# A change to a kernel

A Trainium2 kernel in raw Bass for eight cores. Each change is traced through the code before it is run; then its result is given, and at the end why.

## The inputs

From the reference program:

~~~python
kernel_name = 'mk_prb_d1_jaxref_1024_c22093'
def setup_inputs(seed: int = 0):
    np.random.seed(seed)
    _w = jnp.asarray
    def _L0_attn_setup():
        import jax, jax.numpy as jnp
        import numpy as np
        BSZ, T, DM, N = (8, 4096, 1024, 64)
        LN_EPS = 1e-05
        key = jax.random.key(seed)
        ks = jax.random.split(key, 7)
        return {'x': jax.random.normal(ks[0], (BSZ, T, DM), jnp.float32), 'log_A': jax.random.normal(ks[1], (DM, N), jnp.float32) * 0.01 - 4.0, 'B_param': jax.random.normal(ks[2], (DM, N), jnp.float32) * 0.01, 'C_param': jax.random.normal(ks[3], (DM, N), jnp.float32) * 0.01, 'D_param': jnp.ones((DM,), jnp.float32), 'log_dt': jax.random.normal(ks[4], (DM,), jnp.float32) * 0.01 - 4.0, 'ln_gamma': jnp.ones((DM,), jnp.float32), 'ln_beta': jnp.zeros((DM,), jnp.float32), 'W_out': jax.random.normal(ks[5], (DM, DM), jnp.float32) / np.sqrt(DM).astype(np.float32), 'b_out': jnp.zeros((DM,), jnp.float32)}
    _L0_attn_in = _L0_attn_setup()
    def _L0_ffn_setup():
        import jax, jax.numpy as jnp
        import numpy as np
        EMB = 1024
        FF = 4 * EMB
        def _ternary(w):
            scale = jnp.maximum(jnp.mean(jnp.abs(w)), 1e-08)
            w_t = jnp.clip(jnp.round(w / scale), -1.0, 1.0)
            return w + jax.lax.stop_gradient(w_t - w)
        key = jax.random.key(seed)
        kx, k1, k2, kb1, kb2 = jax.random.split(key, 5)
        x = jax.random.normal(kx, (4, 2048, EMB), dtype=jnp.float32)
        lim1 = 1.0 / np.sqrt(EMB)
        lim2 = 1.0 / np.sqrt(FF)
        W1 = jax.random.uniform(k1, (FF, EMB), jnp.float32, -lim1, lim1)
        b1 = jax.random.uniform(kb1, (FF,), jnp.float32, -lim1, lim1)
        W2 = jax.random.uniform(k2, (EMB, FF), jnp.float32, -lim2, lim2)
        b2 = jax.random.uniform(kb2, (EMB,), jnp.float32, -lim2, lim2)
        return {'x': x, 'W1': W1, 'b1': b1, 'W2': W2, 'b2': b2}
    _L0_ffn_in = _L0_ffn_setup()
    _d = {
        "L0_attn_x": _L0_attn_in["x"],
        "L0_attn_log_A": _L0_attn_in["log_A"],
        "L0_attn_B_param": _L0_attn_in["B_param"],
        "L0_attn_C_param": _L0_attn_in["C_param"],
        "L0_attn_D_param": _L0_attn_in["D_param"],
        "L0_attn_log_dt": _L0_attn_in["log_dt"],
        "L0_attn_ln_gamma": _L0_attn_in["ln_gamma"],
        "L0_attn_ln_beta": _L0_attn_in["ln_beta"],
        "L0_attn_W_out": _L0_attn_in["W_out"],
        "L0_attn_b_out": _L0_attn_in["b_out"],
        "L0_ffn_W1": _L0_ffn_in["W1"],
        "L0_ffn_b1": _L0_ffn_in["b1"],
        "L0_ffn_W2": _L0_ffn_in["W2"],
        "L0_ffn_b2": _L0_ffn_in["b2"],
    }
    _x0 = _d["L0_attn_x"]
    _d["L0_attn_x"] = jax.random.normal(jax.random.fold_in(jax.random.key(seed), 1), (8, 2048, 1024), dtype=_x0.dtype)
    del _x0
    return _d
~~~

## The kernel

This version passes the check below. Parts that the changes do not touch are left out, as marked.

~~~python
import math
import numpy as np
from contextlib import ExitStack
import concourse.bass as bass
import concourse.mybir as mybir
from concourse.bass_utils import run_bass_kernel_spmd
F32 = mybir.dt.float32
BF16 = mybir.dt.bfloat16
FP8 = mybir.dt.float8e4
U8 = mybir.dt.uint8
U32 = mybir.dt.uint32
AF = mybir.ActivationFunctionType
ALU = mybir.AluOpType
AX = mybir.AxisListType
T, D, NS, L, M, FF = 2048, 1024, 64, 128, 16, 4096
NU = 4
KX = 5
NKX = KX + 1
PAIRS = [(k, j) for k in range(NKX) for j in range(k + 1)]
NR = len(PAIRS)
NV = NR + NKX + 1
RW = 64
LAM0 = math.exp(-8.0)
TSn = 2048.0
EPS = 1e-5
NB, BT, NF, NP = 4, 512, 32, 16
ONE8, MINUS8 = 56.0, 184.0
NRES = 7
W1_ORDER = [7, 8, 9, 0, 10, 11, 1, 12, 13, 2, 14, 3, 4, 15, 5, 6]
W1_RANK = {p: i for i, p in enumerate(W1_ORDER)}
STREAM_SLOT = {7: 2, 8: 1, 9: 0, 10: 2, 11: 1, 12: 0, 13: 1, 14: 0, 15: 0}
STREAM_PREV = {10: 7, 11: 8, 12: 9, 13: 11, 14: 12, 15: 14}
STREAM_USE = {p: sum(1 for q in STREAM_SLOT if q < p and STREAM_SLOT[q] == STREAM_SLOT[p])
              for p in STREAM_SLOT}
NMR = 2 * NKX
CW = (NKX + 1) * NMR
RWID = 3 * 512 + 3 * 128
K_ORDER = [0, 1, NU] + list(range(2, NU))
BC_ORDER = [NU] + list(range(NU))
CUTS = [slice(0, 512), slice(512, 1024)]
RES_ORDER = [0, 1, 2, 3] + [e for q in range(2, M // 2) for e in (2 * q + 1, 2 * q)]
PRODUCTS = ["m1", "m5", "m2", "m6", "m3", "m4", "m7"]
NQ = M // 2
N_TOT2 = 74
W2_ORDER = list(range(3, NP)) + [0, 1, 2]
# ... lines 46 to 83 left out
def build_nc():
    nc = bass.Bass("TRN2", target_bir_lowering=False)
    def din(name, shape):
        return nc.dram_tensor(name, shape, F32, kind="ExternalInput")
# ... lines 88 to 102 left out
    out_t = nc.dram_tensor("out", [T, D], F32, kind="ExternalOutput")
    scr_yw = nc.dram_tensor("scr_yw", [T, D], F32)
    cur = [16512]
    def place(size):
        at = cur[0]
        cur[0] = at + (size + 31) // 32 * 32
        assert cur[0] <= 229344, cur[0]
        return at
    def at(name, cols, dt, offset):
        return nc.alloc_sbuf_tensor_at(name, [128, cols], dt, offset=offset)
# ... lines 113 to 136 left out
    p2 = [at("p2_0", 2048, F32, a_XT), at("p2_1", 2048, F32, a_R),
          at("p2_2", 2048, F32, a_XT + 8192)]
# ... lines 139 to 146 left out
    S = at("S", 8 * NR, F32, a_H1 + 30720)
# ... lines 148 to 151 left out
    PF = at("PF", (NU + 1) * 128, F32, a_H2 + 28672)
    wv = [at("wv0", M * 128, BF16, a_H2 + 24576), at("wv1", M * 128, BF16, a_R)]
    PP = [at(f"PP{i}", (NU + 1) * 128, BF16, a_R + 4096 + 1280 * i) for i in range(2)]
# ... lines 155 to 173 left out
    bs = [at("bs0", 16 * 512, FP8, a_XT + 16384), at("bs1", 16 * 512, FP8, a_XT),
          at("bs2", 16 * 512, FP8, a_XT + 8192)]
    fold = [at(f"fold{i}", 512, F32, a_XT + 28672 + 2048 * i) for i in range(2)]
    as_ = [at("as0", 16 * 128, BF16, a_R), at("as1", 16 * 128, BF16, a_R + 4096),
           at("as2", 16 * 128, BF16, a_XT + 24576)]
    w2h = w2q8.ap().rearrange("p (i j n d) -> p j n i d", i=16, j=2, n=2, d=512)
    h0t = h[0].ap().rearrange("p (k i j t) -> p k j i t", k=4, i=16, j=2, t=128)
    def h_block(e, f):
        b, tk = e // 4, e % 4
        if b == 0:
            return h[0][:, tk * 4096 + f * 128:tk * 4096 + (f + 1) * 128]
        return h[b][:, f * BT + tk * 128:f * BT + (tk + 1) * 128]
    def h_half(e, j):
        b, tk = e // 4, e % 4
        if b == 0:
            return h0t[:, tk, j, :, :]
        return h[b].ap().rearrange("p (i j k t) -> p k j i t", i=16, j=2, k=4, t=128)[:, tk, j, :, :]
    def halves_of(t_, width):
        return t_.ap().rearrange("p (i d) -> p i d", d=width)
    def a_sum_at(q):
        if q == 0:
            return [halves_of(t_, 128) for t_ in as_]
        return [halves_of(as_[2], 128), h_half(1, 0), h_half(1, 1)]
    def slot_of(e):
        return e % 4
    def slot_use(e):
        return e // 4 + 1
    mb = [at(f"mb{i}", 2048, U8, a_MB + 2048 * i) for i in range(2)]
# ... lines 202 to 204 left out
    def small(name, cols, dt=F32):
        return at(name, cols, dt, place(cols * (2 if dt == BF16 else 4)))
# ... lines 207 to 228 left out
    pX = nc.alloc_psum_tensor("pX", [128, 1024], F32)
    pQ = nc.alloc_psum_tensor("pQ", [128, 1024], F32)
    pY = nc.alloc_psum_tensor("pY", [128, 1024], F32)
    pW = nc.alloc_psum_tensor("pW", [128, 1024], F32)
# ... lines 233 to 238 left out
    def sem(name):
        return st.enter_context(nc.semaphore(name))
    def quad_banks(q):
        t0, t1 = (pW, pX) if q % 2 == 1 else (pQ, pY)
        return {"a": t0[:, 0:512], "b": t0[:, 512:1024],
                "c": t1[:, 0:512], "d": t1[:, 512:1024]}
    def products_done(q, name):
        return 7 * q + PRODUCTS.index(name) + 1
    def bc_row(t, off, n=128, width=D):
        return bass.AP(t, off, [[0, n], [1, width]])
    with st:
# ... lines 250 to 306 left out
        s_copy = sem("s_copy")
        s_xs = sem("s_xs")
        d_acc = [sem(f"d_acc{i}") for i in range(4)]
        s_fold = sem("s_fold")
        s_q1 = sem("s_q1")
        s_q2 = sem("s_q2")
        s_mm1 = sem("s_mm1")
        s_gelu = sem("s_gelu")
        s_mm2 = sem("s_mm2")
        s_ep = sem("s_ep")
        s_bias = sem("s_bias")
        s_bs = sem("s_bs")
        s_as = sem("s_as")
        s_part = sem("s_part")
        with nc.Block() as blk:
            @blk.sync
            def _(sy):
# ... lines 324 to 330 left out
                def load_x(c):
                    sy.wait_ge(s_xn, c - 3)
                    sy.dma_start(gx[c % 4][:, :],
                                 x_in.ap()[c * 128:(c + 1) * 128, :]).then_inc(d_xl[c % 4], 16)
                def load_w1_sum(p):
# ... lines 336 to 343 left out
                    else:
                        sl = STREAM_SLOT[p]
                        if p in STREAM_PREV:
                            sy.wait_ge(s_ab1, W1_RANK[STREAM_PREV[p]] + 1)
                        sy.dma_start(rw[sl][:, :], src).then_inc(d_rw[sl], 16)
                load_x(4)
                load_x(5)
# ... lines 351 to 371 left out
                def load_w2_sum(i):
                    if i < 4:
                        sy.wait_ge(s_q1, 3 + i + 1)
                    else:
                        sy.wait_ge(s_ab2, i - 3)
                    sy.dma_start(kr[i % 4][:, :],
                                 w2_in.ap()[W2_ORDER[i], :, :]).then_inc(d_kr[i % 4], 16)
                def load_w2(n):
                    if n == 0:
                        sy.wait_ge(s_mm1, NF)
                    elif n == 1:
                        sy.wait_ge(s_ssm, M)
                    elif n == 2:
                        sy.wait_ge(s_mm1, 2 * NF)
                    else:
                        sy.wait_ge(s_q2, n + 1)
                    sy.dma_start(p2[n % 3][:, :], w2_in.ap()[3 + n, :, :]).then_inc(d_p2[n % 3], 16)
                for n in (0, 1, 3, 4, 2, 5, 6, 7, 8):
                    load_w1_again(n)
# ... lines 391 to 394 left out
                for n in range(2, NP - 3):
                    load_w2(n)
                sy.wait_ge(s_q2, NP)
                sy.dma_start(bo_bc[:, :], bc_row(bout, 0)).then_inc(d_bias, 16)
                sy.dma_start(b2_bc[:, :], bc_row(b2, 0)).then_inc(d_bias, 16)
                def load_xr(e):
                    i = slot_of(e)
                    sy.dma_start(xr[i][:, :],
                                 x_in.ap()[e * 128:(e + 1) * 128, :]).then_inc(d_xy[i], 16)
                def store(e):
                    i = slot_of(e)
                    sy.dma_start(out_t.ap()[e * 128:(e + 1) * 128, :],
                                 xr[i][:, :]).then_inc(d_out[i], 16)
                def wait_store(e):
                    sy.wait_ge(d_out[slot_of(e)], 16 * slot_use(e))
                sy.wait_ge(s_bias, 1)
                sy.wait_ge(s_mm2, products_done(0, "m1"))
                load_xr(0)
                sy.wait_ge(s_mm2, products_done(0, "m5"))
                load_xr(1)
                sy.wait_ge(s_mm2, products_done(0, "m7"))
                load_xr(2)
                load_xr(3)
                for q in range(NQ - 1):
                    sy.wait_ge(s_ep, 4 * q + 3)
                    store(2 * q + 1)
                    sy.wait_ge(s_ep, 4 * q + 4)
                    store(2 * q)
                    if q + 2 < NQ:
                        wait_store(2 * q + 1)
                        load_xr(2 * q + 5)
                        wait_store(2 * q)
                        load_xr(2 * q + 4)
                sl = slice((M - 2) * 128, (M - 1) * 128)
                i = slot_of(M - 2)
                sy.wait_ge(s_ep, 4 * NQ - 3)
                sy.dma_start(out_t.ap()[sl, 512:1024], xr[i][:, 512:1024]).then_inc(d_out[i], 16)
                sy.wait_ge(s_ep, 4 * NQ - 1)
                store(M - 1)
                sy.wait_ge(s_ep, 4 * NQ)
                sy.dma_start(out_t.ap()[sl, 0:512], xr[i][:, 0:512]).then_inc(d_out[i], 16)
                for e in range(M - 4, M):
                    sy.wait_ge(d_out[slot_of(e)],
                               16 * (slot_use(e) + (1 if e == M - 2 else 0)))
            @blk.gpsimd
            def _(gp):
                gp.memset(wv[0][:, :], 0.0)
                gp.memset(wv[1][:, :], 0.0)
                gp.memset(Va[0][:, :], 0.0)
                gp.memset(Va[1][:, :], 0.0).then_inc(s_zero, 1)
                gp.dma_start(cID[:, :], cID_in.ap()).then_inc(d_cid, 16)
                gp.dma_start(sel8[0:2 * NU, :], cS_in.ap()).then_inc(d_sel, 16)
                gp.dma_start(cQ[:, :], cQ_in.ap()).then_inc(d_tab, 16)
                gp.dma_start(PF[:, :], cP_in.ap()).then_inc(d_tab, 16)
                gp.wait_ge(s_zero, 1)
                gp.dma_start(wv[0][0:NV, :], cWE_in.ap()).then_inc(d_we, 16)
                gp.dma_start(wv[1][RW:RW + NV, :], cWE_in.ap()).then_inc(d_we, 16)
                gp.wait_ge(d_x[1], 16)
                for q in range(4):
                    gp.dma_start(woT[:, q * 2048:(q + 1) * 2048],
                                 wo_in.ap()[q, :, :]).then_inc(d_wo[q // 2], 16)
                def store_yw(i):
                    gp.wait_ge(s_yWev, i + 1)
                    gp.dma_start(scr_yw.ap()[i * 128:(i + 1) * 128, :],
                                 yws[i % 2][:, :]).then_inc(d_yw[i % 2], 16)
                for i in range(M):
                    store_yw(i)
                for i in range(2):
                    gp.wait_ge(d_yw[i], 16 * 8)
                def add_projection(e):
                    i = slot_of(e)
                    gp.wait_ge(s_xs, RES_ORDER.index(e) + 1)
                    gp.dma_start(xr[i][:, :], scr_yw.ap()[e * 128:(e + 1) * 128, :],
                                 accum_op=ALU.add).then_inc(d_acc[i], 16)
                for q in range(NQ):
                    add_projection(RES_ORDER[2 * q])
                    add_projection(RES_ORDER[2 * q + 1])
            @blk.scalar
            def _(ac):
                ac.dma_start(gh[0:2 * NU, :], bass.AP(rows_in, 512, [[0, NU], [RWID, 2], [1, 512]])
# ... lines 475 to 485 left out
                def gm_evict(i):
                    k = BC_ORDER[i]
                    ac.wait_ge(s_bc, i + 1)
                    ps = pW if i % 2 == 0 else pY
                    ac.activation(gm[k][:, :], ps[:, :], AF.Copy, bias=0.0,
                                  scale=1.0).then_inc(s_gm, 1)
                def sqrt1(g):
                    ac.wait_ge(s_var, g + 1)
                    ac.activation(sd.ap().unsqueeze(2)[:, 2 * g:2 * g + 2, :],
                                  mv3[:, 2 * g:2 * g + 2, 1:2], AF.Sqrt,
                                  bias=cst[:, 2:3]).then_inc(s_sq1, 1)
                def sqrt2(g):
                    ac.wait_ge(s_rs, g + 1)
                    ac.activation(sd2[:, 2 * g:2 * g + 2], y2[:, 2 * g:2 * g + 2], AF.Sqrt,
                                  bias=cst[:, 2:3]).then_inc(s_sq2, 1)
                def normalise(c):
                    ac.wait_ge(s_rs, c // 2 + 1)
                    if c >= 4:
                        ac.wait_ge(s_Q, c - 3)
                    ac.activation(xn[c % 4][:, :], gx[c % 4][:, :], AF.Identity,
                                  bias=sb[:, c:c + 1],
                                  scale=rstd[:, c:c + 1]).then_inc(s_xn, 1)
                def xT_evict(c):
                    ac.wait_ge(s_T, c + 1)
                    if c == 8:
                        ac.wait_ge(s_ab1, W1_RANK[10] + 1)
                    if c == 12:
                        ac.wait_ge(s_ab1, W1_RANK[13] + 1)
                    ac.activation(xT[:, c * 1024:(c + 1) * 1024], xbank[c % 2],
                                  AF.Copy, bias=0.0, scale=1.0).then_inc(s_xTev, 1)
                def VT_evict(c):
                    ac.wait_ge(s_vtr, c + 1)
                    if c >= 2:
                        ac.wait_ge(s_ssm, c - 1)
                    ac.activation(VTs[c % 2][:, :], vbank[:, 0:512], AF.Copy,
                                  bias=0.0, scale=1.0).then_inc(s_vt, 1)
# ... lines 522 to 538 left out
                def yT_evict(i):
                    ac.wait_ge(s_ssm, i + 1)
                    if i >= 2:
                        ac.wait_ge(s_wout, i - 1)
                    ac.activation(yT[i % 2][:, :], pY[:, :], AF.Copy,
                                  bias=0.0, scale=1.0).then_inc(s_yTev, 1)
                def yW_evict(i):
                    ac.wait_ge(s_wout, i + 1)
                    if i >= 2:
                        ac.wait_ge(d_yw[i % 2], 16 * (i // 2))
                    ac.activation(yws[i % 2][:, :], pO[i][:, :], AF.Copy,
                                  bias=0.0, scale=1.0).then_inc(s_yWev, 1)
# ... lines 551 to 598 left out
                def gelu(b, f):
                    n = b * NF + f
                    ac.wait_ge(s_mm1, n + 1)
                    if b == 0:
                        dst = h0t[:, :, f % 2, f // 2, :]
                        src = pA[n % 8].rearrange("p (k t) -> p k t", k=4)
                    else:
                        dst = h[b][:, f * BT:(f + 1) * BT]
                        src = pA[n % 8]
                    ac.activation(dst, src, AF.Gelu,
                                  bias=b1s[:, f:f + 1]).then_inc(s_gelu, 1)
                def abs2(i):
                    ac.wait_ge(d_kr[i % 4], 16 * (i // 4 + 2))
                    if i < 13:
                        dst = kr[i % 4]
                    else:
                        ac.wait_ge(s_ab2, i)
                        dst = junk
                    ac.activation(dst[:, :], kr[i % 4][:, :], AF.Abs,
                                  accum_out=ab2[:, i:i + 1]).then_inc(s_ab2, 1)
# ... lines 619 to 622 left out
                        if done < NP and b * NF + f == 24 + 3 * done:
                            abs2(done)
                            done += 1
                def copy_partial(q, i, name, bank):
                    ac.wait_ge(s_mm2, products_done(q, name))
                    ac.activation(fold[i][:, :], quad_banks(q)[bank], AF.Copy, bias=0.0,
                                  scale=1.0).then_inc(s_copy, 1)
                def scale_residual(e):
                    i = slot_of(e)
                    ac.wait_ge(d_xy[i], 16 * slot_use(e))
                    ac.activation(xr[i][:, :], xr[i][:, :], AF.Identity, bias=sb[:, e:e + 1],
                                  scale=sa[:, e:e + 1]).then_inc(s_xs, 1)
                for q in range(NQ):
                    if q == 1:
                        scale_residual(2)
                        scale_residual(3)
                    if q >= 1:
                        ac.wait_ge(s_fold, q)
                    copy_partial(q, 0, "m5", "a")
                    copy_partial(q, 1, "m2", "b")
                    if q == 0:
                        scale_residual(0)
                        scale_residual(1)
                    elif q + 1 < NQ:
                        scale_residual(2 * q + 3)
                        scale_residual(2 * q + 2)
            @blk.vector
            def _(dv):
                dv.memset(cst[:, 0:1], 0.0)
# ... lines 652 to 657 left out
                def stats(c):
                    if c < 4:
                        dv.wait_ge(d_x[c], 16)
                    else:
                        dv.wait_ge(d_xl[c % 4], 16 * (c // 4))
                    dv.bn_stats(bns[:, c * 12:c * 12 + 6], gx[c % 4][:, 0:512])
                    dv.bn_stats(bns[:, c * 12 + 6:c * 12 + 12], gx[c % 4][:, 512:1024])
                def aggregate(g):
                    dv.bn_aggr(mv[:, 4 * g:4 * g + 2], bns[:, 24 * g:24 * g + 12])
                    dv.bn_aggr(mv[:, 4 * g + 2:4 * g + 4],
                               bns[:, 24 * g + 12:24 * g + 24]).then_inc(s_var, 1)
                def stats_pair(g):
                    stats(2 * g)
                    stats(2 * g + 1)
                    dv.drain()
                    aggregate(g)
# ... lines 674 to 687 left out
                def finish_pair2(g):
                    cs = slice(2 * g, 2 * g + 2)
                    dv.wait_ge(s_sq2, g + 1)
                    dv.reciprocal(rstd2[:, cs], sd2[:, cs])
                    dv.drain()
                def power(k):
                    dv.tensor_tensor(wk[k][:, :], wk[k - 1][:, :], lG[:, :],
                                     ALU.mult).then_inc(s_w, 1)
# ... lines 696 to 742 left out
                def make_V(c):
                    dv.wait_ge(s_Q, c)
                    if c == 1:
                        dv.tensor_copy(S3[:, :, :], q3).then_inc(s_S, 1)
                    else:
                        dv.tensor_tensor(S3[:, :, :], S3[:, :, :], q3, ALU.add).then_inc(s_S, 1)
                    dv.drain()
                    if c >= 2:
                        dv.wait_ge(s_vtr, c - 1)
                    dv.tensor_tensor(v3[c % 2][:, :, 0:NR], S3[:, :, :], m3[:, :, :],
                                     ALU.mult).then_inc(s_vm, 1)
# ... lines 754 to 796 left out
                def set_threshold(src, o):
                    dv.tensor_scalar(thr[:, o:o + 1], src, 1.0 / (FF * D), 1e-8,
                                     ALU.mult, ALU.max)
                    dv.drain()
                    dv.tensor_scalar(thr[:, o + 1:o + 2], thr[:, o:o + 1], 0.5, None, ALU.mult)
                    dv.tensor_scalar(thr[:, o + 2:o + 3], thr[:, o:o + 1], -0.5, None, ALU.mult)
                    dv.drain()
                def quant(src, dst8, dstw, p, o, done):
                    cs = slice(p * 2048, (p + 1) * 2048)
                    ws = slice(p * 512, (p + 1) * 512)
                    dv.tensor_scalar(mb[p % 2][:, :], src[:, :], thr[:, o + 2:o + 3], MINUS8,
                                     ALU.is_lt, ALU.mult)
                    dv.tensor_scalar(dst8[:, cs], src[:, :], thr[:, o + 1:o + 2], ONE8,
                                     ALU.is_gt, ALU.mult)
                    dv.drain()
                    dv.tensor_tensor(dstw[:, ws], dstw[:, ws], mbw[p % 2],
                                     ALU.bitwise_or).then_inc(done, 1)
                dv.wait_ge(s_ab1, NP)
                dv.tensor_reduce(tot[:, 0:1], ab1[:, :], AX.X, ALU.add).then_inc(s_tot1, 1)
                dv.wait_ge(s_sc, 1)
                set_threshold(pQ[:, 0:1], 0)
                for p in range(NP):
# ... lines 819 to 826 left out
                    quant(src, w1qu, w1qw, p, 0, s_q1)
                dv.wait_ge(s_ab2, NP)
                dv.tensor_reduce(tot[:, 1:2], ab2[:, :], AX.X, ALU.add).then_inc(s_tot2, 1)
                dv.wait_ge(s_sc, 2)
                dv.tensor_copy(tot[:, 2:3], pA[(N_TOT2 + 4) % 8][:, 0:1]).then_inc(s_thr2, 1)
                dv.drain()
                set_threshold(tot[:, 2:3], 4)
                for p in range(NP):
# ... lines 835 to 840 left out
                    quant(src, w2qu, w2qw, p, 4, s_q2)
                def b_sum(dst, in0, in1, op, part, parts):
                    c = 16 // parts
                    cs = slice(part * c, (part + 1) * c)
                    return dv.tensor_tensor(dst[:, cs, :], in0[:, cs, :], in1[:, cs, :], op, saturate=False)
                bs3 = [halves_of(bs[i], 512) for i in range(3)]
                def prep(e):
                    i = slot_of(e)
                    dv.wait_ge(d_acc[i], 16 * slot_use(e))
                    dv.tensor_tensor(xr[i][:, :], xr[i][:, :], bo_bc[:, :], ALU.add)
                def a_sum_1(q):
                    dv.tensor_tensor(a_sum_at(q)[0], h_half(2 * q, 0), h_half(2 * q + 1, 1),
                                     ALU.add).then_inc(s_as, 1)
                def a_sum_2(q):
                    dv.tensor_tensor(a_sum_at(q)[1], h_half(2 * q, 0), h_half(2 * q, 1),
                                     ALU.add).then_inc(s_as, 1)
                def a_sum_3(q):
                    dv.tensor_tensor(a_sum_at(q)[2], h_half(2 * q + 1, 0), h_half(2 * q + 1, 1),
                                     ALU.add).then_inc(s_as, 1)
                def a_differences(q):
                    dv.tensor_tensor(h_half(2 * q + 1, 0), h_half(2 * q + 1, 0),
                                     h_half(2 * q, 0), ALU.subtract).then_inc(s_as, 1)
                    dv.tensor_tensor(h_half(2 * q, 1), h_half(2 * q, 1),
                                     h_half(2 * q + 1, 1), ALU.subtract).then_inc(s_as, 1)
                def quad(q):
                    i1, i2 = slot_of(2 * q), slot_of(2 * q + 1)
                    lo, hi = CUTS
                    bank = quad_banks(q)
                    x11, x12 = xr[i1][:, lo], xr[i1][:, hi]
                    x21, x22 = xr[i2][:, lo], xr[i2][:, hi]
                    dv.wait_ge(s_copy, 2 * q + 2)
                    dv.tensor_tensor(fold[0][:, :], fold[0][:, :], fold[1][:, :], ALU.add)
                    dv.drain()
                    dv.tensor_tensor(fold[1][:, :], bank["c"], fold[0][:, :],
                                     ALU.subtract).then_inc(s_part, 1)
                    if q + 1 < NQ:
                        a_sum_1(q + 1)
                        if q == 0:
                            dv.wait_ge(s_mm2, products_done(0, "m6"))
                        a_sum_2(q + 1)
                        if q > 0:
                            a_sum_3(q + 1)
                            a_differences(q + 1)
                    prep(2 * q)
                    prep(2 * q + 1)
                    dv.drain()
                    dv.tensor_tensor(x11, x11, fold[0][:, :], ALU.subtract)
                    dv.tensor_tensor(x22, x22, fold[1][:, :], ALU.add).then_inc(s_fold, 1)
                    dv.drain()
                    dv.wait_ge(s_mm2, products_done(q, "m3"))
                    dv.tensor_tensor(x12, x12, bank["a"], ALU.add).then_inc(s_ep, 1)
                    dv.tensor_tensor(x22, x22, bank["a"], ALU.add)
                    dv.drain()
                    dv.tensor_tensor(x22, x22, bank["d"], ALU.add).then_inc(s_ep, 1)
                    dv.wait_ge(s_mm2, products_done(q, "m4"))
                    if q == 0:
                        a_sum_3(1)
                        a_differences(1)
                    dv.tensor_tensor(x21, x21, bank["b"], ALU.add).then_inc(s_ep, 1)
                    dv.tensor_tensor(x11, x11, bank["b"], ALU.add)
                    dv.drain()
                    dv.wait_ge(s_mm2, products_done(q, "m7"))
                    dv.tensor_tensor(x11, x11, bank["c"], ALU.add).then_inc(s_ep, 1)
                dv.drain()
                dv.wait_ge(s_mm1, 3 * NF)
                b_sum(bs3[0], w2h[:, 0, 0, :, :], w2h[:, 1, 1, :, :], ALU.add, 0,
                      1).then_inc(s_bs, 1)
                dv.wait_ge(d_bias, 32)
                dv.tensor_tensor(bo_bc[:, :], bo_bc[:, :], b2_bc[:, :], ALU.add).then_inc(s_bias, 1)
                b_sum(bs3[1], w2h[:, 0, 0, :, :], w2h[:, 0, 1, :, :], ALU.add, 0,
                      1).then_inc(s_bs, 1)
                b_sum(bs3[2], w2h[:, 1, 0, :, :], w2h[:, 1, 1, :, :], ALU.add, 0,
                      1).then_inc(s_bs, 1)
                dv.drain()
                a_sum_1(0)
                a_sum_2(0)
                b_sum(w2h[:, 0, 1, :, :], w2h[:, 0, 1, :, :], w2h[:, 1, 1, :, :], ALU.subtract,
                      0, 1).then_inc(s_bs, 1)
                dv.wait_ge(s_mm1, 4 * NF)
                a_sum_3(0)
                a_differences(0)
                b_sum(w2h[:, 1, 0, :, :], w2h[:, 1, 0, :, :], w2h[:, 0, 0, :, :], ALU.subtract,
                      0, 1).then_inc(s_bs, 1)
                for q in range(NQ):
                    quad(q)
            @blk.tensor
            def _(te):
                def bc_pair(ps, k):
                    for hf in range(2):
                        r = 2 * k + hf
                        inst = te.matmul(ps[:, hf * 512:(hf + 1) * 512],
                                         sel8[0:2 * NU, r * 128:(r + 1) * 128], mrg[0:2 * NU, :],
                                         start=True, stop=True)
                    inst.then_inc(s_bc, 1)
                def transpose_x(c):
                    te.wait_ge(s_xn, c + 1)
                    if c >= 2:
                        te.wait_ge(s_xTev, c - 1)
                    for b in range(8):
                        inst = te.transpose(xbank[c % 2][:, b * 128:(b + 1) * 128],
                                            xn[c % 4][:, b * 128:(b + 1) * 128], cID[:, :])
                    inst.then_inc(s_T, 1)
                def chunk_Q(c):
                    te.wait_ge(s_u, c + 1)
                    if c >= 1:
                        te.wait_ge(s_S, c)
                    for b in range(8):
                        inst = te.matmul(pQ[:, b * NR:(b + 1) * NR],
                                         xn[c % 4][:, b * 128:(b + 1) * 128], cQs[c % 2][:, :],
                                         start=True, stop=True)
                    inst.then_inc(s_Q, 1)
                def transpose_V(c):
                    te.wait_ge(s_vm, c + 1)
                    if c >= 1:
                        te.wait_ge(s_vt, c)
                    for i in range(4):
                        inst = te.transpose(vbank[:, i * 128:(i + 1) * 128],
                                            Va[c % 2][:, i * 128:(i + 1) * 128], cID[:, :])
                    inst.then_inc(s_vtr, 1)
                def ssm_local(c):
                    te.wait_ge(s_u, c + 1)
                    if c >= 1:
                        te.wait_ge(s_yTev, c)
                    for hb in range(2):
                        for k in K_ORDER:
                            for b in range(4 * hb, 4 * hb + 4):
                                bs = slice(b * 128, (b + 1) * 128)
                                te.matmul(pY[:, bs], u[c % 2][k][:, bs],
                                          PP[c % 2][:, k * 128:(k + 1) * 128],
                                          start=(k == 0 and b == 4 * hb), stop=False)
                def ssm_state(c):
                    te.wait_ge(s_vt, c + 1)
                    for b in range(8):
                        inst = te.matmul(pY[:, b * 128:(b + 1) * 128],
                                         VTs[c % 2][:, (b // 2) * 128:(b // 2 + 1) * 128],
                                         wv[b % 2][:, c * 128:(c + 1) * 128],
                                         start=False, stop=(b % 4 == 3))
                    inst.then_inc(s_ssm, 1)
# ... lines 979 to 1003 left out
                def moment(k):
                    te.wait_ge(s_w, k + 1)
                    inst = te.matmul(pQ[0:NMR, 512:1024], cC[:, k * NMR:(k + 1) * NMR],
                                     wk[k][:, :], start=(k == 0), stop=(k == NKX - 1))
                    if k == NKX - 1:
                        inst.then_inc(s_mrow, 1)
                def moment_columns():
                    te.wait_ge(s_mev, 1)
                    mom = pQ[:, 0:8 * NKX].rearrange("p (k h j) -> p j k h", h=2, j=4)
                    for j in range(4):
                        inst = te.matmul(mom[:, j, :, :], mrow[0:NMR, j * 128:(j + 1) * 128],
                                         cC[0:NMR, NKX * NMR:CW], start=True, stop=True)
                    inst.then_inc(s_mom, 1)
# ... lines 1017 to 1059 left out
                te.matmul(pQ[:, 0:1], onesf[:, :], tot[:, 0:1],
                          start=True, stop=True).then_inc(s_sc, 1)
                wout(M - 1)
                def mm1(b, f):
                    n = b * NF + f
                    if b == 0:
                        te.wait_ge(s_q1, f // 2 + 1)
                    if n == 1:
                        te.wait_ge(s_vt, M)
                    if n == 2:
                        te.wait_ge(s_yTev, M)
                    if n == 4:
                        te.wait_ge(s_yWev, M - 1)
                    if n == 6:
                        te.wait_ge(s_yWev, M)
                    if n >= 8:
                        te.wait_ge(s_gelu, n - 7)
                    if n == N_TOT2:
                        te.wait_ge(s_gelu, n - 3)
                        te.wait_ge(s_tot2, 1)
                        te.matmul(pA[(n + 4) % 8][:, 0:1], onesf[:, :], tot[:, 1:2],
                                  start=True, stop=True).then_inc(s_sc, 1)
                    if n == N_TOT2 + 4:
                        te.wait_ge(s_thr2, 1)
                    x3 = xT[:, b * 4096:(b + 1) * 4096].rearrange("p (c k t) -> p k c t", c=4, k=8)
                    for k in range(8):
                        inst = te.matmul(pA[n % 8],
                                         w1q8[:, f * 1024 + k * 128:f * 1024 + (k + 1) * 128],
                                         x3[:, k, :, :], start=(k == 0), stop=(k == 7))
                    inst.then_inc(s_mm1, 1)
                def product(ps, a, b, onto=False):
                    for i in range(16):
                        inst = te.matmul(ps, a[:, i, :], b[:, i, :],
                                         start=(i == 0 and not onto), stop=(i == 15),
                                         skip_group_check=onto)
                    inst.then_inc(s_mm2, 1)
                def quad(q):
                    bank = quad_banks(q)
                    t1, t2 = 2 * q, 2 * q + 1
                    n_as = 5 * q
                    a_sum = a_sum_at(q)
                    if q == 0:
                        te.wait_ge(s_gelu, 3 * NF + 28)
                    elif q == 1:
                        te.wait_ge(s_gelu, NB * NF)
                    else:
                        te.wait_ge(s_ep, 4 * (q - 1))
                    if q == 0:
                        te.wait_ge(s_bs, 3)
                    te.wait_ge(s_as, n_as + 1)
                    product(bank["c"], a_sum[0], halves_of(bs[0], 512))
                    te.wait_ge(s_as, n_as + 2)
                    product(bank["a"], a_sum[1], w2h[:, 1, 1, :, :])
                    te.wait_ge(s_as, n_as + 3)
                    product(bank["b"], a_sum[2], w2h[:, 0, 0, :, :])
                    te.wait_ge(s_as, n_as + 4)
                    product(bank["d"], h_half(t2, 0), halves_of(bs[1], 512))
                    te.wait_ge(s_copy, 2 * q + 1)
                    if q == 0:
                        te.wait_ge(s_bs, 4)
                    product(bank["a"], h_half(t1, 0), w2h[:, 0, 1, :, :], onto=True)
                    te.wait_ge(s_copy, 2 * q + 2)
                    if q == 0:
                        te.wait_ge(s_bs, 5)
                    product(bank["b"], h_half(t2, 1), w2h[:, 1, 0, :, :], onto=True)
                    te.wait_ge(s_as, n_as + 5)
                    te.wait_ge(s_part, q + 1)
                    product(bank["c"], h_half(t1, 1), halves_of(bs[2], 512), onto=True)
                for b in range(NB):
                    for f in range(NF):
                        mm1(b, f)
# ... lines 1131 to 1137 left out
    def halves(a):
        return a.reshape(2, 512, NS).transpose(0, 2, 1).reshape(128, 512)
    def cols(a):
        return a.reshape(8, 128).T
# ... lines 1142 to 1176 left out
~~~

## The check

Each version is built for the chip and then run in the instruction-level simulator with its race detector on. The run must end, and the outputs must be finite and agree with the reference within bounds. A version can fail by a data race, a semaphore race, a deadlock, NaN or inf, wrong values, a read of memory that it has not written, or a refusal by the build. The simulator fills memory that was never written with NaN and refuses most reads of bytes that still belong to an earlier tile.

## Change 1, to the kernel above

~~~diff
--- before.py
+++ after.py
@@ -38,8 +38,7 @@
 K_ORDER = [0, 1, NU] + list(range(2, NU))
 BC_ORDER = [NU] + list(range(NU))
 CUTS = [slice(0, 512), slice(512, 1024)]
-RES_ORDER = [0, 1, 2, 3] + [e for q in range(2, M // 2) for e in (2 * q + 1, 2 * q)]
-PRODUCTS = ["m1", "m5", "m2", "m6", "m3", "m4", "m7"]
+PRODUCTS = ["p1", "p5", "p6", "p2", "p7", "p3", "p4"]
 NQ = M // 2
 N_TOT2 = 74
 W2_ORDER = list(range(3, NP)) + [0, 1, 2]
@@ -193,7 +192,7 @@
     def a_sum_at(q):
         if q == 0:
             return [halves_of(t_, 128) for t_ in as_]
-        return [halves_of(as_[2], 128), h_half(1, 0), h_half(1, 1)]
+        return [h_half(1, 0), halves_of(as_[2], 128), h_half(1, 1)]
     def slot_of(e):
         return e % 4
     def slot_use(e):
@@ -316,8 +315,9 @@
         s_ep = sem("s_ep")
         s_bias = sem("s_bias")
         s_bs = sem("s_bs")
-        s_as = sem("s_as")
-        s_part = sem("s_part")
+        s_a1, s_a2, s_a3, s_a4 = (sem(f"s_a{i}") for i in range(1, 5))
+        s_u4 = sem("s_u4")
+        s_u7 = sem("s_u7")
         with nc.Block() as blk:
             @blk.sync
             def _(sy):
@@ -408,34 +408,36 @@
                 def wait_store(e):
                     sy.wait_ge(d_out[slot_of(e)], 16 * slot_use(e))
                 sy.wait_ge(s_bias, 1)
-                sy.wait_ge(s_mm2, products_done(0, "m1"))
+                sy.wait_ge(s_mm2, products_done(0, "p5"))
+                sy.wait_ge(s_a2, 1)
                 load_xr(0)
-                sy.wait_ge(s_mm2, products_done(0, "m5"))
+                sy.wait_ge(s_mm2, products_done(0, "p6"))
+                sy.wait_ge(s_a4, 1)
                 load_xr(1)
-                sy.wait_ge(s_mm2, products_done(0, "m7"))
+                sy.wait_ge(s_mm2, products_done(0, "p2"))
                 load_xr(2)
                 load_xr(3)
                 for q in range(NQ - 1):
                     sy.wait_ge(s_ep, 4 * q + 3)
+                    store(2 * q)
+                    sy.wait_ge(s_ep, 4 * q + 4)
                     store(2 * q + 1)
-                    sy.wait_ge(s_ep, 4 * q + 4)
-                    store(2 * q)
                     if q + 2 < NQ:
+                        wait_store(2 * q)
+                        load_xr(2 * q + 4)
                         wait_store(2 * q + 1)
                         load_xr(2 * q + 5)
-                        wait_store(2 * q)
-                        load_xr(2 * q + 4)
-                sl = slice((M - 2) * 128, (M - 1) * 128)
-                i = slot_of(M - 2)
-                sy.wait_ge(s_ep, 4 * NQ - 3)
+                sl = slice((M - 1) * 128, M * 128)
+                i = slot_of(M - 1)
+                sy.wait_ge(s_ep, 4 * NQ - 2)
                 sy.dma_start(out_t.ap()[sl, 512:1024], xr[i][:, 512:1024]).then_inc(d_out[i], 16)
                 sy.wait_ge(s_ep, 4 * NQ - 1)
-                store(M - 1)
+                store(M - 2)
                 sy.wait_ge(s_ep, 4 * NQ)
                 sy.dma_start(out_t.ap()[sl, 0:512], xr[i][:, 0:512]).then_inc(d_out[i], 16)
                 for e in range(M - 4, M):
                     sy.wait_ge(d_out[slot_of(e)],
-                               16 * (slot_use(e) + (1 if e == M - 2 else 0)))
+                               16 * (slot_use(e) + (1 if e == M - 1 else 0)))
             @blk.gpsimd
             def _(gp):
                 gp.memset(wv[0][:, :], 0.0)
@@ -463,12 +465,11 @@
                     gp.wait_ge(d_yw[i], 16 * 8)
                 def add_projection(e):
                     i = slot_of(e)
-                    gp.wait_ge(s_xs, RES_ORDER.index(e) + 1)
+                    gp.wait_ge(s_xs, e + 1)
                     gp.dma_start(xr[i][:, :], scr_yw.ap()[e * 128:(e + 1) * 128, :],
                                  accum_op=ALU.add).then_inc(d_acc[i], 16)
-                for q in range(NQ):
-                    add_projection(RES_ORDER[2 * q])
-                    add_projection(RES_ORDER[2 * q + 1])
+                for e in range(M):
+                    add_projection(e)
             @blk.scalar
             def _(ac):
                 ac.dma_start(gh[0:2 * NU, :], bass.AP(rows_in, 512, [[0, NU], [RWID, 2], [1, 512]])
@@ -623,9 +624,11 @@
                         if done < NP and b * NF + f == 24 + 3 * done:
                             abs2(done)
                             done += 1
-                def copy_partial(q, i, name, bank):
-                    ac.wait_ge(s_mm2, products_done(q, name))
-                    ac.activation(fold[i][:, :], quad_banks(q)[bank], AF.Copy, bias=0.0,
+                def copy_p1_of(q):
+                    ac.wait_ge(s_mm2, products_done(q, "p1"))
+                    if q >= 1:
+                        ac.wait_ge(s_fold, q)
+                    ac.activation(fold[0][:, :], quad_banks(q)["a"], AF.Copy, bias=0.0,
                                   scale=1.0).then_inc(s_copy, 1)
                 def scale_residual(e):
                     i = slot_of(e)
@@ -633,19 +636,15 @@
                     ac.activation(xr[i][:, :], xr[i][:, :], AF.Identity, bias=sb[:, e:e + 1],
                                   scale=sa[:, e:e + 1]).then_inc(s_xs, 1)
                 for q in range(NQ):
-                    if q == 1:
-                        scale_residual(2)
-                        scale_residual(3)
-                    if q >= 1:
-                        ac.wait_ge(s_fold, q)
-                    copy_partial(q, 0, "m5", "a")
-                    copy_partial(q, 1, "m2", "b")
+                    copy_p1_of(q)
                     if q == 0:
                         scale_residual(0)
                         scale_residual(1)
+                        scale_residual(2)
+                        scale_residual(3)
                     elif q + 1 < NQ:
+                        scale_residual(2 * q + 2)
                         scale_residual(2 * q + 3)
-                        scale_residual(2 * q + 2)
             @blk.vector
             def _(dv):
                 dv.memset(cst[:, 0:1], 0.0)
@@ -849,78 +848,83 @@
                     dv.wait_ge(d_acc[i], 16 * slot_use(e))
                     dv.tensor_tensor(xr[i][:, :], xr[i][:, :], bo_bc[:, :], ALU.add)
                 def a_sum_1(q):
-                    dv.tensor_tensor(a_sum_at(q)[0], h_half(2 * q, 0), h_half(2 * q + 1, 1),
-                                     ALU.add).then_inc(s_as, 1)
+                    dv.tensor_tensor(a_sum_at(q)[0], h_half(2 * q + 1, 0), h_half(2 * q + 1, 1),
+                                     ALU.add).then_inc(s_a1, 1)
                 def a_sum_2(q):
-                    dv.tensor_tensor(a_sum_at(q)[1], h_half(2 * q, 0), h_half(2 * q, 1),
-                                     ALU.add).then_inc(s_as, 1)
+                    dv.drain()
+                    dv.tensor_tensor(a_sum_at(q)[1], a_sum_at(q)[0], h_half(2 * q, 0),
+                                     ALU.subtract).then_inc(s_a2, 1)
                 def a_sum_3(q):
-                    dv.tensor_tensor(a_sum_at(q)[2], h_half(2 * q + 1, 0), h_half(2 * q + 1, 1),
-                                     ALU.add).then_inc(s_as, 1)
-                def a_differences(q):
-                    dv.tensor_tensor(h_half(2 * q + 1, 0), h_half(2 * q + 1, 0),
-                                     h_half(2 * q, 0), ALU.subtract).then_inc(s_as, 1)
-                    dv.tensor_tensor(h_half(2 * q, 1), h_half(2 * q, 1),
-                                     h_half(2 * q + 1, 1), ALU.subtract).then_inc(s_as, 1)
+                    dv.tensor_tensor(h_half(2 * q + 1, 0), h_half(2 * q, 0), h_half(2 * q + 1, 0),
+                                     ALU.subtract).then_inc(s_a3, 1)
+                def a_sum_4(q):
+                    dv.drain()
+                    dv.tensor_tensor(a_sum_at(q)[2], h_half(2 * q, 1), a_sum_at(q)[1],
+                                     ALU.subtract).then_inc(s_a4, 1)
                 def quad(q):
                     i1, i2 = slot_of(2 * q), slot_of(2 * q + 1)
                     lo, hi = CUTS
                     bank = quad_banks(q)
                     x11, x12 = xr[i1][:, lo], xr[i1][:, hi]
                     x21, x22 = xr[i2][:, lo], xr[i2][:, hi]
-                    dv.wait_ge(s_copy, 2 * q + 2)
-                    dv.tensor_tensor(fold[0][:, :], fold[0][:, :], fold[1][:, :], ALU.add)
-                    dv.drain()
-                    dv.tensor_tensor(fold[1][:, :], bank["c"], fold[0][:, :],
-                                     ALU.subtract).then_inc(s_part, 1)
-                    if q + 1 < NQ:
+                    def residual():
+                        prep(2 * q)
+                        prep(2 * q + 1)
+                        dv.drain()
+                        dv.tensor_tensor(x21, x21, fold[0][:, :], ALU.add)
+                        dv.tensor_tensor(x12, x12, fold[0][:, :], ALU.add).then_inc(s_fold, 1)
+                        dv.wait_ge(s_mm2, products_done(q, "p2"))
+                        dv.tensor_tensor(x11, x11, bank["a"], ALU.add).then_inc(s_ep, 1)
+                    dv.wait_ge(s_copy, q + 1)
+                    dv.wait_ge(s_mm2, products_done(q, "p6"))
+                    dv.tensor_tensor(fold[0][:, :], fold[0][:, :], bank["b"], ALU.add)
+                    dv.drain()
+                    dv.tensor_tensor(fold[1][:, :], fold[0][:, :], bank["d"],
+                                     ALU.add).then_inc(s_u4, 1)
+                    if 0 < q < NQ - 1:
                         a_sum_1(q + 1)
-                        if q == 0:
-                            dv.wait_ge(s_mm2, products_done(0, "m6"))
                         a_sum_2(q + 1)
-                        if q > 0:
-                            a_sum_3(q + 1)
-                            a_differences(q + 1)
-                    prep(2 * q)
-                    prep(2 * q + 1)
-                    dv.drain()
-                    dv.tensor_tensor(x11, x11, fold[0][:, :], ALU.subtract)
-                    dv.tensor_tensor(x22, x22, fold[1][:, :], ALU.add).then_inc(s_fold, 1)
-                    dv.drain()
-                    dv.wait_ge(s_mm2, products_done(q, "m3"))
-                    dv.tensor_tensor(x12, x12, bank["a"], ALU.add).then_inc(s_ep, 1)
-                    dv.tensor_tensor(x22, x22, bank["a"], ALU.add)
-                    dv.drain()
-                    dv.tensor_tensor(x22, x22, bank["d"], ALU.add).then_inc(s_ep, 1)
-                    dv.wait_ge(s_mm2, products_done(q, "m4"))
+                        a_sum_3(q + 1)
+                    if q in (0, NQ - 1):
+                        residual()
+                    dv.drain()
+                    dv.wait_ge(s_mm2, products_done(q, "p7"))
+                    dv.tensor_tensor(fold[1][:, :], fold[1][:, :], bank["c"],
+                                     ALU.add).then_inc(s_u7, 1)
                     if q == 0:
+                        a_sum_1(1)
+                        dv.drain()
                         a_sum_3(1)
-                        a_differences(1)
-                    dv.tensor_tensor(x21, x21, bank["b"], ALU.add).then_inc(s_ep, 1)
-                    dv.tensor_tensor(x11, x11, bank["b"], ALU.add)
-                    dv.drain()
-                    dv.wait_ge(s_mm2, products_done(q, "m7"))
-                    dv.tensor_tensor(x11, x11, bank["c"], ALU.add).then_inc(s_ep, 1)
+                    if 0 < q < NQ - 1:
+                        residual()
+                    dv.drain()
+                    dv.tensor_tensor(x22, x22, fold[1][:, :], ALU.add).then_inc(s_ep, 1)
+                    dv.wait_ge(s_mm2, products_done(q, "p3"))
+                    if q == 0:
+                        a_sum_2(1)
+                    dv.tensor_tensor(x12, x12, bank["d"], ALU.add).then_inc(s_ep, 1)
+                    if 0 < q < NQ - 1:
+                        a_sum_4(q + 1)
+                    dv.wait_ge(s_mm2, products_done(q, "p4"))
+                    dv.tensor_tensor(x21, x21, bank["c"], ALU.add).then_inc(s_ep, 1)
+                    if q == 0:
+                        a_sum_4(1)
                 dv.drain()
                 dv.wait_ge(s_mm1, 3 * NF)
-                b_sum(bs3[0], w2h[:, 0, 0, :, :], w2h[:, 1, 1, :, :], ALU.add, 0,
+                b_sum(bs3[0], w2h[:, 0, 1, :, :], w2h[:, 0, 0, :, :], ALU.subtract, 0,
                       1).then_inc(s_bs, 1)
                 dv.wait_ge(d_bias, 32)
                 dv.tensor_tensor(bo_bc[:, :], bo_bc[:, :], b2_bc[:, :], ALU.add).then_inc(s_bias, 1)
-                b_sum(bs3[1], w2h[:, 0, 0, :, :], w2h[:, 0, 1, :, :], ALU.add, 0,
-                      1).then_inc(s_bs, 1)
-                b_sum(bs3[2], w2h[:, 1, 0, :, :], w2h[:, 1, 1, :, :], ALU.add, 0,
-                      1).then_inc(s_bs, 1)
                 dv.drain()
                 a_sum_1(0)
                 a_sum_2(0)
-                b_sum(w2h[:, 0, 1, :, :], w2h[:, 0, 1, :, :], w2h[:, 1, 1, :, :], ALU.subtract,
+                a_sum_3(0)
+                b_sum(bs3[1], w2h[:, 1, 1, :, :], bs3[0], ALU.subtract, 0, 1).then_inc(s_bs, 1)
+                b_sum(w2h[:, 0, 1, :, :], w2h[:, 1, 1, :, :], w2h[:, 0, 1, :, :], ALU.subtract,
                       0, 1).then_inc(s_bs, 1)
                 dv.wait_ge(s_mm1, 4 * NF)
-                a_sum_3(0)
-                a_differences(0)
-                b_sum(w2h[:, 1, 0, :, :], w2h[:, 1, 0, :, :], w2h[:, 0, 0, :, :], ALU.subtract,
-                      0, 1).then_inc(s_bs, 1)
+                a_sum_4(0)
+                b_sum(bs3[2], w2h[:, 1, 0, :, :], bs3[1], ALU.subtract, 0, 1).then_inc(s_bs, 1)
                 for q in range(NQ):
                     quad(q)
             @blk.tensor
@@ -1096,35 +1100,36 @@
                 def quad(q):
                     bank = quad_banks(q)
                     t1, t2 = 2 * q, 2 * q + 1
-                    n_as = 5 * q
                     a_sum = a_sum_at(q)
                     if q == 0:
                         te.wait_ge(s_gelu, 3 * NF + 28)
+                        te.wait_ge(s_q2, NP)
                     elif q == 1:
                         te.wait_ge(s_gelu, NB * NF)
                     else:
                         te.wait_ge(s_ep, 4 * (q - 1))
+                    product(bank["a"], h_half(t1, 0), w2h[:, 0, 0, :, :])
+                    if q == 0:
+                        te.wait_ge(s_bs, 1)
+                    te.wait_ge(s_a1, q + 1)
+                    product(bank["d"], a_sum[0], halves_of(bs[0], 512))
+                    if q == 0:
+                        te.wait_ge(s_bs, 2)
+                    te.wait_ge(s_a2, q + 1)
+                    product(bank["b"], a_sum[1], halves_of(bs[1], 512))
+                    te.wait_ge(s_copy, q + 1)
+                    product(bank["a"], h_half(t1, 1), w2h[:, 1, 0, :, :], onto=True)
                     if q == 0:
                         te.wait_ge(s_bs, 3)
-                    te.wait_ge(s_as, n_as + 1)
-                    product(bank["c"], a_sum[0], halves_of(bs[0], 512))
-                    te.wait_ge(s_as, n_as + 2)
-                    product(bank["a"], a_sum[1], w2h[:, 1, 1, :, :])
-                    te.wait_ge(s_as, n_as + 3)
-                    product(bank["b"], a_sum[2], w2h[:, 0, 0, :, :])
-                    te.wait_ge(s_as, n_as + 4)
-                    product(bank["d"], h_half(t2, 0), halves_of(bs[1], 512))
-                    te.wait_ge(s_copy, 2 * q + 1)
+                    te.wait_ge(s_a3, q + 1)
+                    product(bank["c"], h_half(t2, 0), w2h[:, 0, 1, :, :])
+                    te.wait_ge(s_a4, q + 1)
+                    te.wait_ge(s_u4, q + 1)
+                    product(bank["d"], a_sum[2], w2h[:, 1, 1, :, :], onto=True)
                     if q == 0:
                         te.wait_ge(s_bs, 4)
-                    product(bank["a"], h_half(t1, 0), w2h[:, 0, 1, :, :], onto=True)
-                    te.wait_ge(s_copy, 2 * q + 2)
-                    if q == 0:
-                        te.wait_ge(s_bs, 5)
-                    product(bank["b"], h_half(t2, 1), w2h[:, 1, 0, :, :], onto=True)
-                    te.wait_ge(s_as, n_as + 5)
-                    te.wait_ge(s_part, q + 1)
-                    product(bank["c"], h_half(t1, 1), halves_of(bs[2], 512), onto=True)
+                    te.wait_ge(s_u7, q + 1)
+                    product(bank["c"], h_half(t2, 1), halves_of(bs[2], 512), onto=True)
                 for b in range(NB):
                     for f in range(NF):
                         mm1(b, f)
~~~

### Trace

1. The diff, hunk by hunk.
   - `PRODUCTS` becomes p1, p5, p6, p2, p7, p3, p4, and `RES_ORDER` goes.
   - `a_sum_at(q>=1)` becomes `h_half(1,0)`, `as_[2]`, `h_half(1,1)`.
   - `s_as` and `s_part` go; `s_a1`..`s_a4`, `s_u4` and `s_u7` come.
   - Sync: new gates for `load_xr(0..3)`; stores run even tile first; the split last tile becomes M-1.
   - GpSimd: `add_projection` runs in order of e.
   - Scalar: one copy of p1 into `fold[0]` per quad; `scale_residual` in order of e.
   - Vector: new A sums, B sums and quad body.
   - Tensor: seven new products over banks a to d.

2. Does the algebra hold? Let A11, A12 be `h_half(t1,0/1)`, A21, A22 be `h_half(t2,0/1)`, and Bjn be `w2h[:,j,n]`.
   - S1=A21+A22, S2=S1-A11, S3=A11-A21 (in place over A21), S4=A12-S2.
   - T1=B12-B11, T2=B22-T1, T3=B22-B12 (in place over B12), T4=B21-T2.
   - Bank a holds P1, then P1+A12·B21. Bank d holds S1·T1, then adds S4·B22. Bank b holds S2·T2. Bank c holds S3·T3, then adds A22·T4.
   - `fold[0]`=P1+P6=U2 and `fold[1]`=U2+P5, then +P7.
   - x11 gets P1+P2. x12 gets U2+P5+P3, and x21 gets U2+P7+P4 with T4 negated, hence a plus sign. x22 gets U2+P5+P7.
   This is the Winograd form with every sign right.

3. Can FP8 hold the B sums? The codes 56 and 184 are +1 and -1. T1 lies in [-2,2], T2 in [-3,3] and T4 in [-4,4]. These small integers are exact. S2 and S4 are chained bf16 sums and add some rounding; the check's bounds are not printed, but the earlier version also used bf16 sums, so the growth is modest.

4. Same-engine order in the B sums.
   - T2 reads `bs3[0]`; `dv.drain()` stands after the bias add.
   - T3 overwrites B12 after T1 has read it, across that drain.
   - T4 reads `bs3[1]`; `a_sum_4(0)` begins with `dv.drain()`.
   `s_bs` reads 1, 2, 3, 4 for T1, T2, T3, T4. Tensor waits 1 before p5, 2 before p6, 3 before p7, 4 before p4. These match.

5. p1(0) reads B11 and A11 with no B sum. `te.wait_ge(s_q2, NP)` covers the quantised weights, and the gelu wait covers block 0 of h. The quad-0 banks are pQ and pY under the same gelu count as before; pA's definition is left out, but n==2 waiting on pY's evict agrees with pA[0..3] being pQ and pY, freed by gelu 124.

6. Do A sums overwrite live data?
   - S1(0) and S2(0) go to `as0`, `as1` after `s_mm1` 96, in the region written there before. S4(0) in `as2` (xT block 3) waits for `4 * NF`.
   - S3(0) lands in `h_half(1,0)` after S1 has read it, past the drain in `a_sum_2`.
   - Quad 0: S1(1) overwrites `h_half(1,0)` after p7(0). S2(1) overwrites `as2` after p3(0). S4(1) overwrites `h_half(1,1)` after p4(0). Each stands under its own `s_mm2` wait.
   - Quad 3: S1(4) and S2(4) follow the p6(3) wait, so p5(3) and p6(3) have read the old sums, and S4(3) read `as2` back in quad 2. S4(4) follows p3(3).
   - Quad 6 prepares quad 7; quad 7 prepares none.
   Gelu of later blocks is ordered through quad 1's `s_gelu` wait and p6(1). No overwrite is open.

7. RAW on Vector in the quad. `fold[0]` is drained before `fold[1]` is formed; a drain precedes the P7 add, and another precedes x22. In `residual`, the drain follows both preps. x12's second add and x21's second add come after the drain before x22. The Trainium skill warns that a same-engine read after write is unsafe without such separation; here every one has a drain.

8. PSUM accesses. Bank a: the copy at `s_copy` q+1 precedes p2, and x11 reads after p2. Bank d: `s_u4` precedes p3. Bank c: `s_u7` precedes p4. Bank b is read after p6 and next written two quads later, after `s_ep >= 4*(q-1)`. The Trainium skill says two engines on one bank and quadrant at once collide; each handover has a wait. Every Vector add has at most one PSUM input. For accumulation, the second product is `onto`, and no start in the same bank lies between the pair.

9. Does `fold[0]` survive? `copy_p1_of(q)` waits `s_fold` q. That increment sits on the x12 add, after the x21 add; both `fold[0]` readers precede it on a FIFO engine. `fold[1]` belongs to Vector only, with drains between quads.

10. xr slots. Their addresses are left out. `load_xr(0)` follows p5 and `s_a2`, so both readers of `as0` are done. `load_xr(1)` follows p6 and `s_a4`, closing `as1`. Loads 2 and 3 follow p2; old code waited for m7, its last reader of tile 0. If these slots lie in tile 0 of h, p1, p2 and S2..S4 are finished readers. They cannot overlie the bs sums, `as2` or tile 1, which later quads need. This is consistent, though not provable.

11. Deadlock? Quad 0: Vector's `residual` waits `d_acc` for slots 0, 1. That needs p5, p6, S2 and S4, all earlier, then scales 0 and 1 after copy 0. Its p2 wait needs only copy 0. p7 needs S3 and T3; p3 needs `s_u4`, issued before `residual`. Scales 2, 3 need p2 only.
   Quad 1: p6 needs S2(1) and p3 needs S4(1), both from quad 0; `residual` needs tiles 2, 3. Scales 4, 5 need stores of quad 0. Copy 2 needs `s_fold` 2 from quad 1, which does not wait on it. Last quad: no scale, no sums. No cycle appears.

12. Counts. `s_ep` in each quad is x11, x22, x12, x21. At 4q+3 tile 2q is whole, at 4q+4 tile 2q+1. At 30 x22 of tile 15 is stored, at 31 tile 14, at 32 x21; the final wait adds one use for M-1. `s_xs` order 0..15 matches `e + 1`.

13. Weighing: no fault was found. The riskiest access is the early load into xr[2] and xr[3] after p2(0), closed by the p2 wait with `s_a4` already waited. The next is S1(1) over `h_half(1,0)`, closed by the p7(0) wait. The forecast is a pass, with residual doubt on hidden addresses and bounds.

Verdict before the run: it passes the check (chance of passing: 85 in 100).

### Result

The version passed the check.

## Why change 1 passed

A near version failed with a data race:

~~~text
RaceCondition: Single-core race (core 0)
WRITE(xr0_131) without proper synchronization with prior op READ(as0_142) which is DVE instruction #375, but this WRITE is only synchronized with DVE instructions through #374. The current op is SDMA packets on HWDGE queue of SP (qSPDynamicHW) engines 0,1,2,3,4,5,6,7,8,9,10,11,12,13,14,15 (#75 on engine 0).
Prior Instruction I-1720 : DVE TensorTensor out=[dt.bfloat16@as1_143_set:[[2048, 128], [1, 2048]]] in=[dt.bfloat16@as0_142_set:[[2048, 128], [1, 2048]], dt.bfloat16@h0_45_set:[[16384, 128], [256, 16], [1, 128]]] op=AluOpType.subtract  update:S[s_a2]++1
[cut]
~~~

From that version to this one:

~~~diff
--- before.py
+++ after.py
@@ -410,4 +410,5 @@
                 sy.wait_ge(s_bias, 1)
                 sy.wait_ge(s_mm2, products_done(0, "p5"))
+                sy.wait_ge(s_a2, 1)
                 load_xr(0)
                 sy.wait_ge(s_mm2, products_done(0, "p6"))
~~~

The place that the near version broke is the reuse of `as0`'s bytes by `xr[0]`. In the new algebra `as0` has two readers for quad 0: the tensor product p5, which takes `a_sum[0]`, and the Vector subtraction in `a_sum_2(0)`, which takes `a_sum_at(q)[0]`. `load_xr(0)` rewrites those bytes by DMA. The wait `products_done(0, "p5")` covers the first reader only, because p5 itself waits just `s_a1` and `s_bs`, not `s_a2`.

`sy.wait_ge(s_a2, 1)` covers the second: `a_sum_2` raises `s_a2` when its subtraction completes. The near version lacks that line, and its message names exactly this pair: WRITE(xr0_131) by SP's DMA queue against READ(as0_142) by DVE instruction #375, the subtract that carries `update:S[s_a2]++1`. The write was ordered only through DVE #374.

The old kernel needed no such wait there: `a_sum_2(0)` read `h_half(2 * q, 0)` and `h_half(2 * q, 1)`, so m1 was the only reader of `as0`, and `products_done(0, "m1")` was enough. The rule comes from the code and the message: before a DMA rewrites old bytes, its waits must cover every Tensor and Vector reader of them.

On a chip. No chip run of this version is shown, and a pass in the simulator leaves that open.

The trace in hindsight. Step 9 speaks of "both `fold[0]` readers", but the sum into `fold[1]` reads `fold[0]` too; it stands earlier on the same engine, so the order that the step claims holds. Step 6 placed S1(0) and S2(0) in `as0` and `as1`, and step 10 decided the case: `load_xr(0)` follows "p5 and `s_a2`, so both readers of `as0` are done". That is the pair in the near version's message. Step 13 ranked the loads into slots 2 and 3 as riskiest, where the near run shows slot 0 was the tight place; the ranking did not alter the verdict.

Step 10 rested on left-out xr addresses; the message settles that xr0 shares bytes with `as0`. The pass settles, for the simulator, the doubts about the bounds and the other hidden xr addresses.

To carry over. When a sum that only a matmul read becomes an input of a later Vector sum, the DMA that reuses its buffer must wait for the Vector reader as well as the matmul.
